# A change to a kernel

A Trainium2 kernel in raw Bass. Each change is traced through the code before it is run; then its result is given, and at the end why.

## The inputs

From the reference program:

~~~python
kernel_name = 'mk_adj_resnorm_d1_adj_r2_fb9445'
_drawn_inputs = setup_inputs
def setup_inputs(seed: int=0):
    np.random.seed(seed)
    _w = jnp.asarray
    def _rec_inputs():
        import jax
        import jax.numpy as jnp
        _gk = jax.random.key(seed)
        x = -9.806e-05 + 1 * jax.random.normal(jax.random.fold_in(_gk, 1), (4096, 64), jnp.float32)
        _w = (1.0 + jnp.arange(4096, dtype=jnp.float32)) ** (-0.5)
        _w = _w / _w.mean()
        _pij = jnp.clip(0.000488281 * _w[:, None] * _w[None, :], 0.0, 1.0)
        _a = jax.random.uniform(jax.random.fold_in(_gk, 2), (4096, 4096)) < _pij
        adj = _a.astype(jnp.int32)
        return (x, adj)
    x, adj = _rec_inputs()
    def _L0_gnn_setup():
        import jax, jax.numpy as jnp
        import numpy as np
        ALPHA = 0.2
        NEG_BIG = -9000000000000000.0
        key = jax.random.key(seed)
        k1, k2, k3, k4, k5 = jax.random.split(key, 5)
        N, M, F_in, F_out = (4096, 4096, 64, 64)
        item_embs = jax.random.normal(k1, (N, F_in), dtype=jnp.float32)
        entity_embs = jax.random.normal(k2, (M, F_in), dtype=jnp.float32)
        adj = jax.random.randint(k3, (N, M), 0, 2, dtype=jnp.int32)
        W = jax.random.normal(k4, (F_in, F_out), dtype=jnp.float32)
        a = jax.random.normal(k5, (2 * F_out, 1), dtype=jnp.float32)
        return {'item_embs': item_embs, 'entity_embs': entity_embs, 'adj': adj, 'W': W, 'a': a}
    _L0_gnn_all = _L0_gnn_setup()
    _L0_gnn_in = {k: v for k, v in _L0_gnn_all.items() if k in ('entity_embs', 'W', 'a')}
    del _L0_gnn_all
    return {'x': x, 'adj': adj, 'L0_gnn_entity_embs': _L0_gnn_in['entity_embs'], 'L0_gnn_W': _L0_gnn_in['W'], 'L0_gnn_a': _L0_gnn_in['a']}
def setup_inputs(seed=0):
    import zlib
    import numpy as np
    out = dict(_drawn_inputs(seed))
    spreads = {}
    factors = {}
    for name, (base, spread) in spreads.items():
        noise = np.random.default_rng([zlib.crc32(name.encode()), seed]).standard_normal(out[name].shape)
        drawn = base * np.exp(spread * noise) if base else spread * noise
        out[name] = jnp.asarray(drawn.astype(out[name].dtype))
    for name, factor in factors.items():
        out[name] = (out[name] * factor).astype(out[name].dtype)
    return out
~~~

## The kernel

This version passes the check below. Parts that the changes do not touch are left out, as marked.

~~~python
import numpy as np
import concourse.bass as bass
from concourse import mybir
from contextlib import ExitStack
P = 128
N, M, F = 4096, 4096, 64
SIZES = (4, 6, 8, 8, 6)
T = max(SIZES)
NG = len(SIZES)
TILE0 = [sum(SIZES[:g]) for g in range(NG)]
NT = N // P
NB = M // P
STEPS = NG * NB
PAIRS = STEPS // 2
GROUP_PAIRS = NB // 2
# ... lines 16 to 30 stand in the diff
Q = 32
QUADS = P // Q
ALPHA = 0.2
CLEAR = 120.0
# ... lines 35 to 49 stand in the diff
    def rows(a, g):
        part = a[P * TILE0[g]:P * (TILE0[g] + SIZES[g]), :]
        return part.rearrange("(p t) m -> p t m", p=P)
    ctx = ExitStack()
    with ctx:
        def sb(name, shape, dt):
            return ctx.enter_context(nc.sbuf_tensor(name, shape, dt))
        def ps(name, shape, dt):
            return ctx.enter_context(nc.psum_tensor(name, shape, dt))
        def sem(name):
            return ctx.enter_context(nc.semaphore(name))
        raw = sb("raw", [P, RAWS, T, P * CHUNK], bf16)
# ... lines 62 to 86 stand in the diff
        qneg = sb("qneg", [P, NB], fp32)
        place = sb("place", [P, NB], fp32)
# ... lines 89 to 98 left out
        pcol = sb("pcol", [P, NT], fp32)
# ... lines 100 to 102 left out
        qmin_neg = sb("qmin_neg", [P, 1], fp32)
        qinv = sb("qinv", [P, 1], fp32)
        qstep = sb("qstep", [P, 1], fp32)
        qbase = sb("qbase", [P, 1], fp32)
        empty = sb("empty", [P, NT], fp32)
# ... lines 108 to 134 stand in the diff
        out_done = sem("out_done")
        ident_done = sem("ident_done")
        iota_done = sem("iota_done")
        stack_done = sem("stack_done")
        const_done = sem("const_done")
        wa_mm = sem("wa_mm")
        wa_done = sem("wa_done")
# ... lines 142 to 147 left out
        qg_mm = sem("qg_mm")
        qg_done = sem("qg_done")
# ... lines 150 to 159 stand in the diff
        p_all_mm = sem("p_all_mm")
        shift_step = sem("shift_step")
# ... lines 162 to 168 stand in the diff
        hist_copied = sem("hist_copied")
        spread_mm = sem("spread_mm")
        st_step = sem("st_step")
        d_done = sem("d_done")
        row_mm = sem("row_mm")
        drow_done = sem("drow_done")
        x_done = sem("x_done")
        z_done = sem("z_done")
        w_done = sem("w_done")
        w_used = sem("w_used")
        acc_free = sem("acc_free")
        turn_sums_mm = sem("turn_sums_mm")
# ... lines 181 to 196 stand in the diff
            return P * SIZES[g]
        def half(g):
            return SIZES[g] // 2
        def fourth(g):
            return -(-SIZES[g] // QUADS)
        def fourths(g):
            return [(k, t, min(fourth(g), SIZES[g] - t)) for k, t in enumerate(range(0, SIZES[g], fourth(g)))]
        def features_at(g, t):
            at = P * (t % half(g)) + F * (t // half(g))
            return slice(at, at + F)
        def made_by(s):
            if s < 0:
# ... lines 209 to 232 stand in the diff
            def load(n):
                g, c = divmod(n, NB // CHUNK)
                if n >= RAWS:
# ... lines 236 to 335 stand in the diff
                part = wts[:, i % SLOTS, 0:cols(g)]
# ... lines 337 to 382 stand in the diff
                    s = NB * g + b
                    for j in range(made_by(s - 1), made_by(s)):
# ... lines 385 to 398 stand in the diff
            e_last = e[:, 0:SIZES[NG - 1], :]
            act.activation(e_last, e_last, ACT.Exp).then_inc(last_elu_done, 1)
        @block.vector
        def _(dve):
            dve.memset(onesf[:, :], 1.0).then_inc(const_done, 1)
            dve.memset(mhalf[:, :], -0.5).then_inc(const_done, 1)
            dve.memset(code_bias[:, :], -FLOOR * LN2).then_inc(const_done, 1)
            dve.memset(ent_sb[:, :, F:FA], 1.0).then_inc(const_done, 1)
            dve.wait_ge(const_done, 1)
            dve.wait_ge(w_in, 16)
# ... lines 409 to 425 stand in the diff
                dve.wait_ge(qcol_step, 2)
                dve.tensor_reduce(qm[:, 0:1], qcol[:, :], AX.X, ALU.max).then_inc(qm_done, 1)
                dve.tensor_scalar(qneg[:, :], qcol[:, :], -1.0, None, ALU.mult).then_inc(qcol_step, 1)
                dve.wait_ge(qcol_step, 3)
                dve.tensor_reduce(qm[:, 1:2], qneg[:, :], AX.X, ALU.max).then_inc(qm_done, 1)
                dve.tensor_scalar(q_bend[:, :], qcol[:, :], ALPHA - 1, None, ALU.mult)
            def q_scale():
# ... lines 433 to 439 stand in the diff
                dve.wait_ge(qg_done, 1)
                dve.tensor_tensor(qabs[:, :], qg[:, 0:1], qg[:, 1:2], ALU.max)
                dve.tensor_tensor(qrange[:, :], qg[:, 0:1], qg[:, 1:2], ALU.add).then_inc(q_step, 1)
                dve.wait_ge(q_step, 1)
                dve.tensor_scalar(margin[:, :], qrange[:, :], 0.01, 1e-6, ALU.mult, ALU.add).then_inc(q_step, 1)
# ... lines 445 to 447 left out
                dve.tensor_tensor(qmin_neg[:, :], qg[:, 1:2], margin[:, :], ALU.add)
                dve.scalar_tensor_tensor(qrange[:, :], margin[:, :], 2.0, qrange[:, :], ALU.mult, ALU.add).then_inc(q_step, 1)
                dve.wait_ge(q_step, 4)
                dve.tensor_scalar(qstep[:, :], qrange[:, :], 1.0 / (CODES * SPAN), None, ALU.mult)
# ... lines 452 to 458 stand in the diff
                dve.wait_ge(q_step, 7)
                dve.wait_ge(iota_done, 1)
                dve.tensor_tensor(offs, place[:, :].unsqueeze(2).to_broadcast([P, NB, CODES]),
                                  steps_k[:, :].unsqueeze(1).to_broadcast([P, NB, CODES]), ALU.subtract).then_inc(offs_done, 1)
                dve.wait_ge(offs_done, 1)
                dve.tensor_scalar(offs, offs, 1.0, None, ALU.min).then_inc(offs_done, 1)
                dve.tensor_scalar(steps_key[:, :], steps_k[:, :], SPAN, None, ALU.mult)
                for c in range(2):
# ... lines 467 to 475 stand in the diff
                dve.tensor_reduce(p_all[0:1, :], misc[0:1, 320:320 + P], AX.X, ALU.max).then_inc(p_all_done, 1)
            def find_shift():
                dve.wait_ge(p_all_mm, 1)
                dve.tensor_scalar(reach[:, :], misc[:, 448:449], qg[:, 0:1], 0.0, ALU.add, ALU.max).then_inc(shift_step, 1)
                dve.tensor_scalar(shift[:, :], qg[:, 0:1], ALPHA, CLEAR, ALU.mult, ALU.add).then_inc(shift_step, 1)
# ... lines 481 to 484 left out
            def decode(g):
# ... lines 486 to 488 left out
                found = misc[:, 0:CODES * m].rearrange("p (t k) -> p t k", k=CODES)
                key_of = lambda a: a[:, 0:m, :]
                dve.wait_ge(spread_mm, g + 1)
# ... lines 492 to 502 stand in the diff
                dve.wait_ge(st_step, n + 4)
                dve.tensor_tensor(st[:, 1, 0:m], st[:, 0, 0:m], pcol[:, s], ALU.add).then_inc(st_step, 1)
                dve.wait_ge(st_step, n + 5)
                dve.tensor_scalar(st[:, 2, 0:m], st[:, 1, 0:m], 0.0, 1 - ALPHA, ALU.max, ALU.mult).then_inc(st_step, 1)
                dve.wait_ge(st_step, n + 6)
                dve.scalar_tensor_tensor(st[:, 2, 0:m], st[:, 0, 0:m], ALPHA, st[:, 2, 0:m], ALU.mult, ALU.add).then_inc(st_step, 1)
                dve.wait_ge(st_step, n + 7)
# ... lines 510 to 653 stand in the diff
            def add_hist(j):
                g, pair = divmod(j, GROUP_PAIRS)
                n = P * half(g)
# ... lines 657 to 663 stand in the diff
                    i = 2 * j + k
                    for c in range(2):
                        to = Q * (2 * c + k)
                        ins = pe.matmul(hist[to:to + Q, 0:n], codes[:, i % NB, :], mask[:, i % RING, n * c:n * c + n],
                                        start=(pair == 0), stop=(pair == GROUP_PAIRS - 1))
                ins.then_inc(hist_mm, 1)
# ... lines 670 to 675 stand in the diff
                    ins = pe.matmul(misc[:, 2 * CODES * r:2 * CODES * r + 2 * CODES], hist_sb[:, P * r:P * r + P],
                                    stack[:, :, :].rearrange("p c k -> p (c k)"), start=True, stop=True)
                ins.then_inc(spread_mm, 1)
            def make_row(g):
                pe.wait_ge(d_done, g + 1)
                for t in range(SIZES[g]):
                    ins = pe.transpose(row_ps[:, P * t:P * t + P], dcol[:, t:t + 1].to_broadcast([P, P]), ident[:, :])
                ins.then_inc(row_mm, 1)
# ... lines 684 to 694 stand in the diff
                    for f in range(2):
                        to = F * k + Q * f
                        pe.matmul(acc[0][to:to + Q, 0:n], ent_sb[:, b, Q * f:Q * f + Q], part[:, n * k:n * k + n],
# ... lines 698 to 715 left out
            def turn_back(g):
                if g + 1 < NG:
                    pe.wait_ge(sums_taken, g + 1)
                else:
                    pe.wait_ge(drow_done, NG)
# ... lines 721 to 752 stand in the diff
            for g in range(NG):
                for b in range(NB):
                    s = NB * g + b
# ... lines 756 to 761 stand in the diff
                        turn_back(g - 1)
                    if g + 1 < NG and b == SPREAD_AT:
                        spread_hist(g + 1)
                    if g + 1 < NG and b == ROW_AT:
# ... lines 766 to 777 left out
    parts = [x[P * a:P * (a + n)].reshape(P, n, F).transpose(2, 1, 0).reshape(F, P * n) for a, n in zip(TILE0, SIZES)]
    xT = np.concatenate(parts, axis=1)
    ent_blocks = ent.reshape(NB, P, F).transpose(1, 0, 2)
    turned_in = np.concatenate([ent.T, xT], axis=0)
# ... lines 782 to 791 left out
~~~

## The check

Each version is built for the chip and then run in the instruction-level simulator with its race detector on. The run must end, and the outputs must be finite and agree with the reference within bounds. A version can fail by a data race, a semaphore race, a deadlock, NaN or inf, wrong values, a read of memory that it has not written, or a refusal by the build. The simulator fills memory that was never written with NaN and refuses most reads of bytes that still belong to an earlier tile.

## Change 1, to the kernel above

~~~diff
--- before.py
+++ after.py
@@ -16,15 +16,14 @@
 CHUNK = 8
 CHUNKS = STEPS // CHUNK
 RAWS = 3
-PIECE = 4
 RING = 40
 SLOTS = 5
-XS = 3
+XS = 4
 LAG = 3
-PARTS = 6
 CODES = 32
 SPAN = 128.0
 FLOOR = 100.0
+LIFT = 40.0
 LN2 = 0.6931471805599453
 SUM_BLOCKS = 7
 FA = F + 1
@@ -35,15 +34,16 @@
 EPS = 1e-5
 ACC_AT = 3
 TURN_SUMS_AT = 6
-SUMS_AT = 7
 TURN_BACK_AT = 10
-FEATS_AT = 11
-ELU_AT = 14
+ELU_AT = 15
 HIST_COPY_AT = 27
 SPREAD_AT = 29
 DECODE_AT = 28
 ROW_AT = 31
-DROW_AT = 30
+DROW_AT = 31
+P_ROWS_AT = range(2, 23, 3)
+SUMS_AT = 23
+SUMS_TAKEN_AT = 27
 def attention_layernorm(nc, x, adj, ent_blocks, turned_in, weights_in, out):
     fp32, bf16, i32 = mybir.dt.float32, mybir.dt.bfloat16, mybir.dt.int32
     ALU, ACT, AX = mybir.AluOpType, mybir.ActivationFunctionType, mybir.AxisListType
@@ -62,25 +62,21 @@
         mask = sb("mask", [P, RING, P * T], bf16)
         pb = sb("pb", [P, N], fp32)
         ent_sb = sb("ent_sb", [P, NB, FA], fp32)
-        x_sb = sb("x_sb", [P, T, F], fp32)
+        x_sb = sb("x_sb", [P, NT, F], fp32)
         wts = sb("wts", [P, SLOTS, P * T], fp32)
         xm = sb("xm", [P, XS, P * T], bf16)
         drow = sb("drow", [P, 2, P * T], bf16)
         codes = sb("codes", [P, NB, CODES], bf16)
         ident = sb("ident", [P, P], bf16)
         w_sb = sb("w_sb", [F, 2 * F + 2], fp32)
-        a_rep = sb("a_rep", [F, 2, P], fp32)
-        p_rep = sb("p_rep", [P, P], fp32)
-        wa2_row = sb("wa2_row", [P, F], fp32)
+        wa_row = sb("wa_row", [P, 2, F], fp32)
         onesf = sb("onesf", [P, P], fp32)
         identf = sb("identf", [P, P], fp32)
         stack = sb("stack", [P, 2, CODES], fp32)
         steps_k = sb("steps_k", [P, CODES], fp32)
         steps_key = sb("steps_key", [P, CODES], fp32)
         code_bias = sb("code_bias", [P, 1], fp32)
-        hist_sb = sb("hist_sb", [P, P * T // 2], fp32)
         above = sb("above", [P, T, CODES], fp32)
-        keys = sb("keys", [P, T, CODES], fp32)
         acc_sb = sb("acc_sb", [P, P * T // 2], fp32)
         wsum_sb = sb("wsum_sb", [P, 2 * P], fp32)
         qcol = sb("qcol", [P, NB], fp32)
@@ -108,27 +104,24 @@
         st = sb("st", [P, 4, T], fp32)
         dcol = sb("dcol", [P, T], bf16)
         ent_sum = sb("ent_sum", [P, FA], fp32)
-        h = sb("h", [P, T, FA], fp32)
         e = sb("e", [P, T, F], fp32)
         y = sb("y", [P, T, F], fp32)
         total = sb("total", [P, T], fp32)
-        minus1 = sb("minus1", [P, T], fp32)
         mean = sb("mean", [P, T], fp32)
         var = sb("var", [P, T], fp32)
         rstd = sb("rstd", [P, T], fp32)
         mhalf = sb("mhalf", [P, T], fp32)
-        y_out = sb("y_out", [P, T, F], fp32)
         ent_wa2 = wts[:, 0:2, :].rearrange("p s (b f) -> p (s b) f", f=F)
         offs = wts[:, 2, 0:NB * CODES].rearrange("p (b k) -> p b k", k=CODES)
-        turned = mask[F:2 * F, RING - 8:RING, :].rearrange("p s n -> p (s n)").bitcast(fp32)
+        a_rep = wts[0:F, 4, 0:2 * P].rearrange("f (k m) -> f k m", k=2)
+        hist_sb = acc_sb
+        x_wa1 = mask[:, RING - 8:RING - 4, :].rearrange("p s n -> p (s n)").bitcast(fp32).rearrange("p (t f) -> p t f", f=F)
         pairs = [ps(f"pairs{i}", [P, 2, P * T], bf16) for i in range(2)]
         acc = [ps(f"acc{i}", [P, 512], fp32) for i in range(2)]
         hist = ps("hist", [P, 512], fp32)
         misc = ps("misc", [P, 512], fp32)
         row_ps = misc[:, :].bitcast(bf16)
-        p_bank = [acc[0], acc[1], hist]
         w_in = sem("w_in")
-        x_turned_in = [sem(f"x_turned_in{k}") for k in range(2)]
         ent_in = sem("ent_in")
         adj_in = [sem(f"adj_in{i}") for i in range(RAWS)]
         x_in = sem("x_in")
@@ -150,10 +143,9 @@
         q_step = sem("q_step")
         offs_done = sem("offs_done")
         codes_done = sem("codes_done")
+        pcol_step = sem("pcol_step")
         p_mm = sem("p_mm")
         p_rows = sem("p_rows")
-        pcol_mm = sem("pcol_mm")
-        pcol_done = sem("pcol_done")
         p_top_done = sem("p_top_done")
         p_top_mm = sem("p_top_mm")
         p_all_done = sem("p_all_done")
@@ -162,7 +154,6 @@
         bias_done = sem("bias_done")
         sum_mm = sem("sum_mm")
         sum_done = sem("sum_done")
-        clamp_done = sem("clamp_done")
         pair_mm = sem("pair_mm")
         mask_done = sem("mask_done")
         hist_mm = sem("hist_mm")
@@ -181,16 +172,15 @@
         sums_taken = sem("sums_taken")
         turn_back_mm = sem("turn_back_mm")
         feats_taken = sem("feats_taken")
-        ep_step = sem("ep_step")
+        fin_step = sem("fin_step")
         att_done = sem("att_done")
-        elu_step = sem("elu_step")
         elu_done = sem("elu_done")
+        var_done = sem("var_done")
+        rstd_done = sem("rstd_done")
         y_done = sem("y_done")
         last_step = sem("last_step")
         last_att_done = sem("last_att_done")
         last_elu_done = sem("last_elu_done")
-        last_var_done = sem("last_var_done")
-        last_rstd_done = sem("last_rstd_done")
         last_done = sem("last_done")
         block = ctx.enter_context(nc.Block())
         def cols(g):
@@ -209,24 +199,18 @@
                 return GROUP_PAIRS
             first = NB - (RING - NB)
             return min(PAIRS, (s + RING) // 2 if s >= first else GROUP_PAIRS + GROUP_PAIRS * s // first)
-        def pieces_of(pair):
-            return 2 * pair // PIECE + 1
         @block.sync
         def _(sp):
             sp.dma_start(w_sb[:, :], weights_in).then_inc(w_in, 16)
             sp.dma_start(ent_sb[:, :, 0:F], ent_blocks).then_inc(ent_in, 16)
-            for k in range(2):
-                part = slice(N // 2 * k, N // 2 * (k + 1))
-                sp.dma_start(turned[:, part], turned_in[F:2 * F, part]).then_inc(x_turned_in[k], 16)
-            sp.dma_start(x_sb[:, 0:SIZES[0], :], rows(x, 0)).then_inc(x_in, 16)
+            for g in range(NG):
+                sp.dma_start(x_sb[:, TILE0[g]:TILE0[g] + SIZES[g], :], rows(x, g)).then_inc(x_in, 16)
             for g in range(NG):
                 if g < NG - 1:
                     sp.wait_ge(y_done, g + 1)
                 else:
                     sp.wait_ge(last_done, 1)
-                sp.dma_start(rows(out, g), y_out[:, 0:SIZES[g], :]).then_inc(out_done, 16)
-                if g + 1 < NG:
-                    sp.dma_start(x_sb[:, 0:SIZES[g + 1], :], rows(x, g + 1)).then_inc(x_in, 16)
+                sp.dma_start(rows(out, g), y[:, 0:SIZES[g], :]).then_inc(out_done, 16)
             sp.wait_ge(out_done, 16 * NG)
         @block.gpsimd
         def _(pool):
@@ -236,100 +220,51 @@
                     pool.wait_ge(pair_mm, (n - RAWS + 1) * CHUNK // 2)
                 pool.dma_start(raw[:, n % RAWS, 0:SIZES[g], :],
                                rows(adj, g)[:, :, P * CHUNK * c:P * CHUNK * (c + 1)]).then_inc(adj_in[n % RAWS], 16)
-            chained = [0]
-            def chain(ins):
-                chained[0] += 1
-                ins.then_inc(ep_step, 1)
-                pool.wait_ge(ep_step, chained[0])
-            def add_up(to_sum, src, n):
-                width = F // 2
-                while width:
-                    to = e[:, 0:n, 0:width] if width > 1 else to_sum[:, 0:n].unsqueeze(2)
-                    chain(pool.tensor_tensor(to, src[:, 0:n, 0:width], src[:, 0:n, width:2 * width], ALU.add))
-                    src, width = e, width // 2
-            def finish(g, part):
+            def deviation(g):
                 n = SIZES[g]
-                y_g, e_g, x_gr = y[:, 0:n, :], e[:, 0:n, :], x_sb[:, 0:n, :]
-                small = lambda a: a[:, 0:n]
-                spread = lambda a: a[:, 0:n].unsqueeze(2).to_broadcast([P, n, F])
-                if part == 0:
-                    h_g, none = h[:, 0:n, 0:F], empty[:, TILE0[g]:TILE0[g] + n]
-                    pool.wait_ge(d_done, g + 1)
-                    pool.wait_ge(sum_done, 1)
-                    chain(pool.tensor_tensor(e_g, ent_sum[:, 0:F].unsqueeze(1).to_broadcast([P, n, F]),
-                                             none.unsqueeze(2).to_broadcast([P, n, F]), ALU.mult))
-                    chain(pool.tensor_scalar(small(total), none, float(M), 0.0, ALU.mult, ALU.add))
-                    pool.wait_ge(sums_taken, g + 1)
-                    chain(pool.tensor_tensor(small(total).unsqueeze(2), small(total).unsqueeze(2), h[:, 0:n, F:FA], ALU.add))
-                    chain(pool.tensor_tensor(small(total), small(total), small(minus1), ALU.pow))
-                    pool.wait_ge(feats_taken, g + 1)
-                    chain(pool.tensor_tensor(h_g, h_g, e_g, ALU.add))
-                    pool.wait_ge(x_in, 16 * (g + 1))
-                    chain(pool.tensor_tensor(y_g, h_g, spread(total), ALU.mult))
-                    pool.tensor_tensor(y_g, y_g, x_gr, ALU.add).then_inc(att_done, 1)
-                elif part == 1:
-                    pool.wait_ge(elu_done, g + 1)
-                    chain(pool.tensor_tensor(y_g, y_g, e_g, ALU.add))
-                    chain(pool.tensor_tensor(y_g, y_g, x_gr, ALU.add))
-                elif part == 2:
-                    add_up(mean, y, n)
-                    chain(pool.tensor_scalar(small(mean), small(mean), 1.0 / F, 0.0, ALU.mult, ALU.add))
-                elif part == 3:
-                    chain(pool.tensor_tensor(y_g, y_g, spread(mean), ALU.subtract))
-                    chain(pool.tensor_tensor(e_g, y_g, y_g, ALU.mult))
-                elif part == 4:
-                    add_up(var, e, n)
-                    chain(pool.tensor_scalar(small(var), small(var), 1.0 / F, EPS, ALU.mult, ALU.add))
-                    chain(pool.tensor_tensor(small(rstd), small(var), small(mhalf), ALU.pow))
-                else:
-                    if g >= 1:
-                        pool.wait_ge(out_done, 16 * g)
-                    pool.tensor_tensor(y_out[:, 0:n, :], y_g, spread(rstd), ALU.mult).then_inc(y_done, 1)
+                pool.wait_ge(var_done, g + 1)
+                pool.tensor_tensor(rstd[:, 0:n], var[:, 0:n], mhalf[:, 0:n], ALU.pow).then_inc(rstd_done, 1)
             pool.wait_ge(w_in, 16)
             load(0)
             pool.iota(steps_k[:, :], [[1, CODES]], base=0, channel_multiplier=0,
                       allow_small_or_imprecise_dtypes=True).then_inc(iota_done, 1)
             pool.memset(ident[:, :], 0.0).then_inc(ident_done, 1)
             pool.memset(identf[:, :], 0.0).then_inc(ident_done, 1)
-            pool.memset(minus1[:, :], -1.0).then_inc(ident_done, 1)
-            pool.wait_ge(ident_done, 3)
+            pool.wait_ge(ident_done, 2)
             pool.affine_select(out=identf[:, :], in_=identf[:, :], compare_op=ALU.not_equal, fill=1.0,
                                base=0, pattern=[[-1, P]], channel_multiplier=1).then_inc(ident_done, 1)
             pool.affine_select(out=ident[:, :], in_=ident[:, :], compare_op=ALU.not_equal, fill=1.0,
                                base=0, pattern=[[-1, P]], channel_multiplier=1).then_inc(ident_done, 1)
             for n in range(1, RAWS):
                 load(n)
-            parts = []
-            for g in range(NG - 1):
-                first = (g + 1) * (NB // CHUNK) + (RING - NB) // CHUNK + RAWS + 4
-                parts += [(first + part // 2, g, part) for part in range(PARTS)]
+            deviations = 0
             for n in range(RAWS, CHUNKS):
                 load(n)
-                while parts and parts[0][0] <= n:
-                    finish(*parts.pop(0)[1:])
-            for _, g, part in parts:
-                finish(g, part)
-            n = SIZES[NG - 1]
-            pool.wait_ge(last_var_done, 1)
-            pool.tensor_tensor(rstd[:, 0:n], var[:, 0:n], mhalf[:, 0:n], ALU.pow).then_inc(last_rstd_done, 1)
+                if n == 4 * deviations + 13:
+                    deviation(deviations)
+                    deviations += 1
+            for g in range(deviations, NG):
+                deviation(g)
         @block.scalar
         def _(act):
             act.wait_ge(const_done, 2)
             act.activation(rstd[:, :], mhalf[:, :], ACT.Exp)
             def p_row(c):
                 act.wait_ge(p_mm, c + 1)
-                act.activation(pb[:, 512 * c:512 * c + 512], p_bank[c % 3][:, :], ACT.Copy,
-                               scale=1 - ALPHA).then_inc(p_rows, 1)
+                act.activation(pb[:, 512 * c:512 * c + 512], misc[:, :], ACT.Copy, scale=1 - ALPHA).then_inc(p_rows, 1)
             def store_pair(j):
                 i = 2 * j
                 act.wait_ge(pair_mm, j + 1)
                 if i >= RING:
-                    act.wait_ge(x_done, i + 2 - RING)
+                    act.wait_ge(x_done, (i - RING) // 2 + 1)
                 n = cols(i // NB)
-                act.activation(mask[:, i % RING:i % RING + 2, 0:n], pairs[j % 2][:, :, 0:n], ACT.Copy).then_inc(mask_done, 1)
+                act.activation(mask[:, i % RING:i % RING + 2, 0:n], pairs[j % 2][:, :, 0:n], ACT.Relu,
+                               scale=2.0 ** LIFT).then_inc(mask_done, 1)
             def copy_hist(g):
                 n = P * half(g)
                 act.wait_ge(hist_mm, GROUP_PAIRS * (g + 1))
+                if g >= 2:
+                    act.wait_ge(turn_back_mm, g - 1)
                 act.activation(hist_sb[:, 0:n], hist[:, 0:n], ACT.Copy).then_inc(hist_copied, 1)
             def weights(g, b):
                 i = NB * g + b
@@ -337,46 +272,33 @@
                 act.wait_ge(z_done, i + 1)
                 act.activation(part, part, ACT.Exp, bias=q_bias[:, b:b + 1]).then_inc(w_done, 1)
             def elu(g):
-                y_g, e_g = y[:, 0:SIZES[g], :], e[:, 0:SIZES[g], :]
+                e_g = e[:, 0:SIZES[g], :]
                 act.wait_ge(att_done, g + 1)
-                act.activation(e_g, y_g, ACT.Relu, scale=-1.0).then_inc(elu_step, 1)
-                act.wait_ge(elu_step, 2 * g + 1)
-                act.activation(e_g, e_g, ACT.Exp, scale=-1.0).then_inc(elu_step, 1)
-                act.activation(y_g, y_g, ACT.Relu)
-                act.wait_ge(elu_step, 2 * g + 2)
-                act.activation(e_g, e_g, ACT.Copy, bias=-1.0).then_inc(elu_done, 1)
+                act.activation(e_g, e_g, ACT.Exp).then_inc(elu_done, 1)
+            def take_row(g):
+                act.wait_ge(row_mm, g + 1)
+                if g >= 2:
+                    act.wait_ge(x_done, GROUP_PAIRS * (g - 1))
+                act.activation(drow[:, g % 2, 0:cols(g)], row_ps[:, 0:cols(g)], ACT.Copy).then_inc(drow_done, 1)
             def take_acc(g):
                 act.wait_ge(w_used, NB * (g + 1))
                 if g:
                     act.wait_ge(turn_back_mm, g)
+                act.wait_ge(spread_mm, min(g + 2, NG))
                 rows_of_sums = Q * len(fourths(g))
                 act.activation(acc_sb[:, 0:P * half(g)], acc[0][:, 0:P * half(g)], ACT.Copy)
                 act.activation(wsum_sb[0:rows_of_sums, 0:P * fourth(g)], acc[1][0:rows_of_sums, 0:P * fourth(g)],
                                ACT.Copy).then_inc(acc_free, 1)
-            def take_sums(g):
-                act.wait_ge(turn_sums_mm, g + 1)
-                if g:
-                    act.wait_ge(y_done, g)
-                for k, t, n in fourths(g):
-                    ins = act.activation(h[:, t:t + n, F:FA],
-                                         misc[:, 0:QUADS * n].rearrange("p (c k) -> p c k", k=QUADS)[:, :, k:k + 1], ACT.Copy)
-                ins.then_inc(sums_taken, 1)
-            def take_feats(g):
-                act.wait_ge(turn_back_mm, g + 1)
-                m = half(g)
-                for k in range(2):
-                    ins = act.activation(h[:, m * k:m * k + m, 0:F],
-                                         misc[:, 0:P * m].rearrange("p (t f) -> p t f", f=P)[:, :, F * k:F * k + F], ACT.Copy)
-                ins.then_inc(feats_taken, 1)
-            for c in range(8):
-                p_row(c)
-            for j in range(2):
+            for j in range(4):
                 store_pair(j)
             act.wait_ge(offs_done, 2)
             act.activation(codes[:, :, :], offs, ACT.Exp, bias=code_bias[:, :], scale=SPAN * LN2).then_inc(codes_done, 1)
-            for j in range(2, GROUP_PAIRS):
+            for j in range(4, GROUP_PAIRS):
                 store_pair(j)
+                if j == 10:
+                    p_row(0)
             copy_hist(0)
+            take_row(0)
             act.wait_ge(bias_done, 1)
             for g in range(NG):
                 for b in range(NB):
@@ -385,14 +307,14 @@
                         store_pair(j)
                     if g and b == ACC_AT:
                         take_acc(g - 1)
-                    if g and b == SUMS_AT:
-                        take_sums(g - 1)
-                    if g and b == FEATS_AT:
-                        take_feats(g - 1)
+                    if g == 0 and b in P_ROWS_AT:
+                        p_row(1 + P_ROWS_AT.index(b))
                     if g and b == ELU_AT:
                         elu(g - 1)
                     if g + 1 < NG and b == HIST_COPY_AT:
                         copy_hist(g + 1)
+                    if g + 1 < NG and b == DROW_AT:
+                        take_row(g + 1)
                     weights(g, b)
             take_acc(NG - 1)
             act.wait_ge(last_att_done, 1)
@@ -409,17 +331,11 @@
             dve.tensor_tensor(a_rep[:, :, :], onesf[0:F, :].unsqueeze(1).to_broadcast([F, 2, P]),
                               w_sb[:, 2 * F:2 * F + 2].unsqueeze(2).to_broadcast([F, 2, P]), ALU.mult).then_inc(rep_done, 1)
             dve.wait_ge(wa_mm, 1)
-            dve.tensor_copy(p_rep[F:2 * F, :], acc[0][F:2 * F, 0:P]).then_inc(wa_done, 1)
-            dve.tensor_copy(wa2_row[:, :], acc[0][:, 2 * P:2 * P + F]).then_inc(wa_done, 1)
-            dve.wait_ge(wa_done, 2)
-            def clamp(k):
-                n, part = divmod(k, CHUNK // PIECE)
-                dve.wait_ge(adj_in[n % RAWS], 16 * (n // RAWS + 1))
-                piece = raw[:, n % RAWS, 0:SIZES[n // (NB // CHUNK)], P * PIECE * part:P * PIECE * (part + 1)]
-                dve.tensor_scalar(piece, piece, 1.0, 0.0, ALU.min, ALU.max).then_inc(clamp_done, 1)
+            dve.tensor_copy(wa_row[:, :, :], acc[0][:, 0:2 * F].rearrange("p (k f) -> p k f", f=F)).then_inc(wa_done, 1)
+            dve.wait_ge(wa_done, 1)
             def q_columns():
                 dve.wait_ge(ent_in, 16)
-                dve.tensor_tensor(ent_wa2[:, :, :], ent_sb[:, :, 0:F], wa2_row[:, :].unsqueeze(1).to_broadcast([P, NB, F]),
+                dve.tensor_tensor(ent_wa2[:, :, :], ent_sb[:, :, 0:F], wa_row[:, 1, :].unsqueeze(1).to_broadcast([P, NB, F]),
                                   ALU.mult).then_inc(qcol_step, 1)
                 dve.wait_ge(qcol_step, 1)
                 dve.tensor_reduce(qcol[:, :], ent_wa2[:, :, :], AX.X, ALU.add).then_inc(qcol_step, 1)
@@ -433,7 +349,7 @@
                 dve.wait_ge(qm_mm, 1)
                 dve.tensor_reduce(q_two[:, :], misc[0:2, 0:P], AX.X, ALU.max).then_inc(q_two_done, 1)
                 dve.wait_ge(q_two_done, 1)
-                dve.wait_ge(ident_done, 4)
+                dve.wait_ge(ident_done, 3)
                 dve.tensor_scalar(q_diag[:, :], identf[0:2, 0:2], q_two[:, :], None, ALU.mult).then_inc(q_diag_done, 1)
                 dve.wait_ge(qg_mm, 1)
                 dve.tensor_copy(qg[:, :], misc[:, P:P + 2]).then_inc(qg_done, 1)
@@ -452,7 +368,7 @@
                 dve.tensor_scalar(qrange[:, :], qrange[:, :], 1.0 / CODES, None, ALU.mult).then_inc(q_step, 1)
                 dve.wait_ge(q_step, 5)
                 dve.reciprocal(qinv[:, :], qrange[:, :])
-                dve.scalar_tensor_tensor(qbase[:, :], qstep[:, :], FLOOR - 127.0, qmin_neg[:, :], ALU.mult,
+                dve.scalar_tensor_tensor(qbase[:, :], qstep[:, :], FLOOR - LIFT - 127.0, qmin_neg[:, :], ALU.mult,
                                          ALU.subtract).then_inc(q_step, 1)
                 dve.wait_ge(q_step, 6)
                 dve.tensor_scalar(place[:, :], qcol[:, :], qmin_neg[:, :], qinv[:, :], ALU.add, ALU.mult).then_inc(q_step, 1)
@@ -467,9 +383,12 @@
                     dve.tensor_tensor(stack[:, c, :], identf[:, 2 * Q * c:2 * Q * c + Q], identf[:, 2 * Q * c + Q:2 * Q * c + 2 * Q],
                                       ALU.add).then_inc(stack_done, 1)
             def p_columns():
-                dve.wait_ge(pcol_mm, 1)
-                dve.tensor_copy(pcol[:, :], misc[:, 256:256 + NT]).then_inc(pcol_done, 1)
-                dve.wait_ge(pcol_done, 1)
+                dve.wait_ge(x_in, 16 * NG)
+                dve.tensor_tensor(x_wa1[:, :, :], x_sb[:, :, :], wa_row[:, 0, :].unsqueeze(1).to_broadcast([P, NT, F]),
+                                  ALU.mult).then_inc(pcol_step, 1)
+                dve.wait_ge(pcol_step, 1)
+                dve.tensor_reduce(pcol[:, :], x_wa1[:, :, :], AX.X, ALU.add).then_inc(pcol_step, 1)
+                dve.wait_ge(pcol_step, 2)
                 dve.tensor_reduce(p_top[:, :], pcol[:, :], AX.X, ALU.max).then_inc(p_top_done, 1)
             def p_highest():
                 dve.wait_ge(p_top_mm, 1)
@@ -492,11 +411,11 @@
                 dve.scalar_tensor_tensor(key_of(above), found, 0.0, steps_key[:, :].unsqueeze(1).to_broadcast([P, m, CODES]),
                                          ALU.is_gt, ALU.mult).then_inc(st_step, 1)
                 dve.wait_ge(st_step, n + 1)
-                dve.scalar_tensor_tensor(key_of(keys), found.bitcast(i32), 2.0 ** -23, key_of(above), ALU.mult,
+                dve.scalar_tensor_tensor(key_of(above), found.bitcast(i32), 2.0 ** -23, key_of(above), ALU.mult,
                                          ALU.add).then_inc(st_step, 1)
                 dve.wait_ge(st_step, n + 2)
                 dve.tensor_reduce(st[:, 3, 0:m].rearrange("p (c r) -> p r c", c=2),
-                                  key_of(keys).rearrange("p (r c) k -> p r c k", c=2), AX.X, ALU.max).then_inc(st_step, 1)
+                                  key_of(above).rearrange("p (r c) k -> p r c k", c=2), AX.X, ALU.max).then_inc(st_step, 1)
                 dve.wait_ge(st_step, n + 3)
                 dve.tensor_scalar(empty[:, s], st[:, 3, 0:m], 1.0, None, ALU.is_le)
                 dve.tensor_scalar(st[:, 0, 0:m], st[:, 3, 0:m], qstep[:, :], qbase[:, :], ALU.mult, ALU.add).then_inc(st_step, 1)
@@ -510,144 +429,166 @@
                 if g:
                     dve.wait_ge(row_mm, g)
                 dve.tensor_scalar(dcol[:, 0:m], st[:, 2, 0:m], -1.0, shift[:, :], ALU.mult, ALU.add).then_inc(d_done, 1)
-            def take_row(g):
-                dve.wait_ge(row_mm, g + 1)
-                if g >= 2:
-                    dve.wait_ge(x_done, NB * (g - 1))
-                dve.tensor_copy(drow[:, g % 2, 0:cols(g)], row_ps[:, 0:cols(g)]).then_inc(drow_done, 1)
-            def masked(i):
+            def masked(j):
+                i = 2 * j
                 g, n = i // NB, cols(i // NB)
-                dve.wait_ge(mask_done, i // 2 + 1)
+                dve.wait_ge(mask_done, j + 1)
                 dve.wait_ge(drow_done, g + 1)
                 if i >= XS:
-                    dve.wait_ge(z_done, i - XS + 1)
-                dve.tensor_tensor(xm[:, i % XS, 0:n], mask[:, i % RING, 0:n], drow[:, g % 2, 0:n], ALU.mult).then_inc(x_done, 1)
+                    dve.wait_ge(z_done, i - XS + 2)
+                dve.tensor_tensor(xm[:, i % XS:i % XS + 2, 0:n], mask[:, i % RING:i % RING + 2, 0:n],
+                                  drow[:, g % 2, 0:n].unsqueeze(1).to_broadcast([P, 2, n]), ALU.min).then_inc(x_done, 1)
             def exponents(g, b):
                 i, n = NB * g + b, cols(g)
                 if i >= SLOTS:
                     dve.wait_ge(w_used, i - SLOTS + 1)
-                dve.wait_ge(x_done, i + 1)
+                dve.wait_ge(x_done, i // 2 + 1)
                 dve.scalar_tensor_tensor(wts[:, i % SLOTS, 0:n], pb[:, P * TILE0[g]:P * TILE0[g] + n], q_bend[:, b:b + 1],
                                          xm[:, i % XS, 0:n], ALU.max, ALU.add).then_inc(z_done, 1)
-            def finish_last():
-                g, n = NG - 1, SIZES[NG - 1]
-                y_g, e_g, x_gr = y[:, 0:n, :], e[:, 0:n, :], x_sb[:, 0:n, :]
+            fin = [0]
+            def fin_wait():
+                dve.wait_ge(fin_step, fin[0])
+            def fin_inc(ins):
+                fin[0] += 1
+                ins.then_inc(fin_step, 1)
+            def totals(g, sums):
+                k, c, n = len(fourths(g)), fourth(g), SIZES[g]
+                order = lambda a: a.rearrange("p (k c) -> p k c", c=c)
+                dve.wait_ge(turn_sums_mm, g + 1)
+                ins = dve.scalar_tensor_tensor(order(total[:, 0:n]), order(empty[:, TILE0[g]:TILE0[g] + n]), float(M),
+                                               sums[:, 0:QUADS * c].rearrange("p (c k) -> p k c", k=QUADS)[:, 0:k, :],
+                                               ALU.mult, ALU.add)
+                ins.then_inc(sums_taken, 1)
+                dve.wait_ge(sums_taken, g + 1)
+                fin_inc(dve.reciprocal(total[:, 0:n], total[:, 0:n]))
+            def features(g):
+                dve.wait_ge(turn_back_mm, g + 1)
+                dve.wait_ge(sum_done, 1)
+                if g:
+                    dve.wait_ge(out_done, 16 * g)
+                for t in range(SIZES[g]):
+                    row = TILE0[g] + t
+                    ins = dve.scalar_tensor_tensor(y[:, t, :], ent_sum[:, 0:F], empty[:, row:row + 1],
+                                                   misc[:, features_at(g, t)], ALU.mult, ALU.add)
+                ins.then_inc(feats_taken, 1)
+                dve.wait_ge(feats_taken, g + 1)
+            def finish(g, part):
+                n = SIZES[g]
+                y_g, e_g, x_gr = y[:, 0:n, :], e[:, 0:n, :], x_sb[:, TILE0[g]:TILE0[g] + n, :]
                 spread = lambda a: a[:, 0:n].unsqueeze(2).to_broadcast([P, n, F])
-                chained = [0]
-                def chain(ins):
-                    chained[0] += 1
-                    ins.then_inc(last_step, 1)
-                    dve.wait_ge(last_step, chained[0])
-                dve.wait_ge(y_done, g)
-                dve.wait_ge(turn_sums_mm, g + 1)
-                for k, t0, m in fourths(g):
-                    for c in range(m):
-                        t, row, at = t0 + c, TILE0[g] + t0 + c, QUADS * c + k
-                        dve.scalar_tensor_tensor(h[:, t, F:FA], ent_sum[:, F:FA], empty[:, row:row + 1],
-                                                 hist[:, at:at + 1], ALU.mult, ALU.add)
-                dve.wait_ge(turn_back_mm, g + 1)
-                for t in range(n):
-                    row = TILE0[g] + t
-                    ins = dve.scalar_tensor_tensor(h[:, t, 0:F], ent_sum[:, 0:F], empty[:, row:row + 1],
-                                                   misc[:, features_at(g, t)], ALU.mult, ALU.add)
-                chain(ins)
-                chain(dve.reciprocal(total[:, 0:n], h[:, 0:n, F]))
-                dve.wait_ge(x_in, 16 * (g + 1))
-                chain(dve.tensor_tensor(y_g, h[:, 0:n, 0:F], spread(total), ALU.mult))
-                chain(dve.tensor_tensor(y_g, y_g, x_gr, ALU.add))
-                dve.tensor_scalar(e_g, y_g, 0.0, None, ALU.min).then_inc(last_att_done, 1)
-                chain(dve.scalar_tensor_tensor(y_g, y_g, 0.0, x_gr, ALU.max, ALU.add))
-                dve.wait_ge(last_elu_done, 1)
-                chain(dve.scalar_tensor_tensor(y_g, e_g, -1.0, y_g, ALU.add, ALU.add))
-                chain(dve.tensor_reduce(mean[:, 0:n], y_g, AX.X, ALU.add))
-                chain(dve.scalar_tensor_tensor(y_g, spread(mean), -1.0 / F, y_g, ALU.mult, ALU.add))
-                chain(dve.tensor_tensor(e_g, y_g, y_g, ALU.mult))
-                chain(dve.tensor_reduce(var[:, 0:n], e_g, AX.X, ALU.add))
-                dve.tensor_scalar(var[:, 0:n], var[:, 0:n], 1.0 / F, EPS, ALU.mult, ALU.add).then_inc(last_var_done, 1)
-                dve.wait_ge(last_rstd_done, 1)
-                dve.wait_ge(out_done, 16 * g)
-                dve.tensor_tensor(y_out[:, 0:n, :], y_g, spread(rstd), ALU.mult).then_inc(last_done, 1)
+                if part == 0:
+                    totals(g, misc if g + 1 < NG else hist)
+                elif part == 1:
+                    features(g)
+                elif part == 2:
+                    fin_wait()
+                    fin_inc(dve.tensor_tensor(y_g, y_g, spread(total), ALU.mult))
+                elif part == 3:
+                    fin_wait()
+                    fin_inc(dve.tensor_tensor(y_g, y_g, x_gr, ALU.add))
+                elif part == 4:
+                    fin_wait()
+                    dve.tensor_scalar(e_g, y_g, 0.0, None, ALU.min).then_inc(att_done, 1)
+                    fin_inc(dve.scalar_tensor_tensor(y_g, y_g, 0.0, x_gr, ALU.max, ALU.add))
+                elif part == 5:
+                    fin_wait()
+                    dve.wait_ge(elu_done, g + 1)
+                    fin_inc(dve.scalar_tensor_tensor(y_g, e_g, -1.0, y_g, ALU.add, ALU.add))
+                elif part == 6:
+                    fin_wait()
+                    fin_inc(dve.tensor_reduce(mean[:, 0:n], y_g, AX.X, ALU.add))
+                elif part == 7:
+                    fin_wait()
+                    fin_inc(dve.scalar_tensor_tensor(y_g, spread(mean), -1.0 / F, y_g, ALU.mult, ALU.add))
+                elif part == 8:
+                    fin_wait()
+                    fin_inc(dve.tensor_tensor(e_g, y_g, y_g, ALU.mult))
+                elif part == 9:
+                    fin_wait()
+                    fin_inc(dve.tensor_reduce(var[:, 0:n], e_g, AX.X, ALU.add))
+                elif part == 10:
+                    fin_wait()
+                    dve.tensor_scalar(var[:, 0:n], var[:, 0:n], 1.0 / F, EPS, ALU.mult, ALU.add).then_inc(var_done, 1)
+                else:
+                    dve.wait_ge(rstd_done, g + 1)
+                    dve.tensor_tensor(y_g, y_g, spread(rstd), ALU.mult).then_inc(
+                        y_done if g + 1 < NG else last_done, 1)
             q_columns()
             q_scale()
-            clamped = [0]
-            def clamp_to(pair):
-                while clamped[0] < min(pieces_of(pair), STEPS // PIECE):
-                    clamp(clamped[0])
-                    clamped[0] += 1
-            clamp_to(3)
             p_columns()
-            clamp_to(5)
             p_highest()
-            clamp_to(7)
             find_shift()
-            dve.wait_ge(sum_mm, 1)
-            dve.tensor_reduce(ent_sum[:, :], acc[1][:, 0:FA * SUM_BLOCKS].rearrange("p (b f) -> p f b", f=FA),
-                              AX.X, ALU.add).then_inc(sum_done, 1)
-            clamp_to(GROUP_PAIRS - 1)
             decode(0)
-            take_row(0)
-            dve.wait_ge(p_rows, 8)
+            dve.wait_ge(p_rows, 1)
             masked(0)
+            fin_at = {7: 0, 11: 1, 12: 2, 13: 3, 14: 4, 17: 5, 18: 6, 19: 7, 20: 8, 21: 9, 22: 10, 25: 11}
             for g in range(NG):
                 for b in range(NB):
                     s = NB * g + b
-                    clamp_to(made_by(s + 2))
+                    if g == 0 and b == SUMS_TAKEN_AT:
+                        dve.wait_ge(sum_mm, 1)
+                        dve.tensor_reduce(ent_sum[:, :], misc[:, 0:FA * SUM_BLOCKS].rearrange("p (b f) -> p f b", f=FA),
+                                          AX.X, ALU.add).then_inc(sum_done, 1)
+                    if g and b in fin_at:
+                        finish(g - 1, fin_at[b])
                     if g + 1 < NG and b == DECODE_AT:
                         decode(g + 1)
-                    if g + 1 < NG and b == DROW_AT:
-                        take_row(g + 1)
-                    if s + 1 < STEPS:
-                        masked(s + 1)
+                    if b % 2 and s + 1 < STEPS:
+                        if b == NB - 1:
+                            dve.wait_ge(p_rows, 8)
+                        masked(s // 2 + 1)
                     exponents(g, b)
-            finish_last()
+            for part in range(12):
+                finish(NG - 1, part)
         @block.tensor
         def _(pe):
             pe.wait_ge(w_in, 16)
             pe.wait_ge(rep_done, 1)
-            pe.matmul(acc[0][:, 0:2 * P], w_sb[:, 0:2 * F], a_rep[:, :, :].rearrange("f k m -> f (k m)"),
-                      start=True, stop=True)
-            pe.matmul(acc[0][:, 2 * P:2 * P + F], a_rep[:, 1, :], w_sb[:, 0:F], start=True, stop=True).then_inc(wa_mm, 1)
-            def p_row(c):
-                if c % 4 == 0:
-                    pe.wait_ge(x_turned_in[c // 4], 16)
-                if c >= 3:
-                    pe.wait_ge(p_rows, c - 2)
-                pe.matmul(p_bank[c % 3][:, :], p_rep[F:2 * F, :], turned[:, 512 * c:512 * c + 512],
-                          start=True, stop=True).then_inc(p_mm, 1)
+            for k in range(2):
+                ins = pe.matmul(acc[0][:, F * k:F * k + F], a_rep[:, k, :], w_sb[:, 0:F], start=True, stop=True)
+            ins.then_inc(wa_mm, 1)
             def q_highest():
                 pe.wait_ge(qm_done, 2)
-                pe.wait_ge(ident_done, 4)
+                pe.wait_ge(ident_done, 3)
                 pe.matmul(misc[0:2, 0:P], qm[:, :], identf[:, :], start=True, stop=True).then_inc(qm_mm, 1)
             def q_to_all():
                 pe.wait_ge(q_diag_done, 1)
                 pe.matmul(misc[:, P:P + 2], onesf[0:2, :], q_diag[:, :], start=True, stop=True).then_inc(qg_mm, 1)
-            def p_columns():
-                for t in range(NT):
-                    ins = pe.matmul(misc[:, 256 + t:257 + t], turned[:, P * t:P * t + P], p_rep[F:2 * F, 0:1],
-                                    start=True, stop=True)
-                ins.then_inc(pcol_mm, 1)
+            def p_row(c):
+                pe.wait_ge(pcol_step, 2)
+                if c == 0:
+                    pe.wait_ge(shift_step, 2)
+                if c == 1:
+                    pe.wait_ge(drow_done, 1)
+                if c:
+                    pe.wait_ge(p_rows, c)
+                for t in range(4):
+                    ins = pe.transpose(misc[:, P * t:P * t + P], pcol[:, 4 * c + t:4 * c + t + 1].to_broadcast([P, P]), identf[:, :])
+                ins.then_inc(p_mm, 1)
             def p_highest():
                 pe.wait_ge(p_top_done, 1)
                 pe.matmul(misc[0:1, 320:320 + P], p_top[:, :], identf[:, :], start=True, stop=True).then_inc(p_top_mm, 1)
             def p_to_all():
                 pe.wait_ge(p_all_done, 1)
                 pe.matmul(misc[:, 448:449], onesf[0:1, :], p_all[0:1, :], start=True, stop=True).then_inc(p_all_mm, 1)
-            def entity_sums():
-                pe.wait_ge(p_rows, 8)
-                pe.wait_ge(ent_in, 16)
-                pe.wait_ge(const_done, 4)
-                for b in range(0, NB, SUM_BLOCKS):
-                    k = min(SUM_BLOCKS, NB - b)
-                    ins = pe.matmul(acc[1][:, 0:FA * k], onesf[:, :], ent_sb[:, b:b + k, :].rearrange("p b f -> p (b f)"),
-                                    start=(b == 0), stop=(b + k >= NB))
-                ins.then_inc(sum_mm, 1)
+            def entity_sums(k):
+                b = SUM_BLOCKS * k
+                n = min(SUM_BLOCKS, NB - b)
+                if k == 0:
+                    pe.wait_ge(p_rows, 8)
+                    pe.wait_ge(const_done, 4)
+                ins = pe.matmul(misc[:, 0:FA * n], onesf[:, :], ent_sb[:, b:b + n, :].rearrange("p b f -> p (b f)"),
+                                start=(b == 0), stop=(b + n >= NB))
+                if b + n >= NB:
+                    ins.then_inc(sum_mm, 1)
             def turn_pair(j):
-                pe.wait_ge(clamp_done, pieces_of(j))
+                n = 2 * j // CHUNK
+                pe.wait_ge(adj_in[n % RAWS], 16 * (n // RAWS + 1))
                 if j >= 2:
                     pe.wait_ge(mask_done, j - 1)
                 for k in range(2):
                     i = 2 * j + k
-                    n, at = i // CHUNK, P * (i % CHUNK)
+                    at = P * (i % CHUNK)
                     for t in range(SIZES[i // NB]):
                         ins = pe.transpose(pairs[j % 2][:, k, P * t:P * t + P], raw[:, n % RAWS, t, at:at + P], ident[:, :])
                 ins.then_inc(pair_mm, 1)
@@ -657,7 +598,6 @@
                 pe.wait_ge(mask_done, j + 1)
                 if j == 0:
                     pe.wait_ge(codes_done, 1)
-                    pe.wait_ge(p_rows, 8)
                 if g and pair == 0:
                     pe.wait_ge(hist_copied, g)
                 for k in range(2):
@@ -670,6 +610,11 @@
             def spread_hist(g):
                 pe.wait_ge(hist_copied, g + 1)
                 pe.wait_ge(stack_done, 2)
+                if g == 0:
+                    pe.wait_ge(shift_step, 3)
+                    pe.wait_ge(p_rows, 1)
+                if g == 1:
+                    pe.wait_ge(sum_done, 1)
                 if g >= 2:
                     pe.wait_ge(feats_taken, g - 1)
                 for r in range(half(g)):
@@ -684,11 +629,8 @@
             def weigh(g, b):
                 i = NB * g + b
                 pe.wait_ge(w_done, i + 1)
-                if b == 0:
-                    if g:
-                        pe.wait_ge(acc_free, g)
-                    else:
-                        pe.wait_ge(sum_done, 1)
+                if b == 0 and g:
+                    pe.wait_ge(acc_free, g)
                 part = wts[:, i % SLOTS, :]
                 n = P * half(g)
                 for k in range(2):
@@ -721,32 +663,24 @@
                 for t in range(half(g)):
                     ins = pe.transpose(misc[:, P * t:P * t + P], acc_sb[:, P * t:P * t + P], identf[:, :])
                 ins.then_inc(turn_back_mm, 1)
-            pe.wait_ge(wa_done, 2)
-            for c in range(5):
-                p_row(c)
             q_highest()
-            for c in range(5, 7):
-                p_row(c)
             q_to_all()
-            p_row(7)
-            pe.wait_ge(ident_done, 5)
-            for j in range(4):
-                turn_pair(j)
-            p_columns()
+            pe.wait_ge(ident_done, 4)
             hists = [0]
             def hist_to(pair):
                 while hists[0] < pair:
                     add_hist(hists[0])
                     hists[0] += 1
-            for j in range(4, GROUP_PAIRS):
+            for j in range(GROUP_PAIRS):
                 turn_pair(j)
                 if j == 5:
                     p_highest()
                 if j == 7:
                     p_to_all()
-                if j == 6:
-                    entity_sums()
-                hist_to(j - 1)
+                if j == 9:
+                    p_row(0)
+                if j >= 4:
+                    hist_to(j - 1)
             hist_to(GROUP_PAIRS)
             spread_hist(0)
             make_row(0)
@@ -756,6 +690,10 @@
                     for j in range(made_by(s - 1), made_by(s)):
                         turn_pair(j)
                     hist_to(made_by(s - 2))
+                    if g == 0 and b in P_ROWS_AT:
+                        p_row(1 + P_ROWS_AT.index(b))
+                    if g == 0 and 0 <= b - SUMS_AT < -(-NB // SUM_BLOCKS):
+                        entity_sums(b - SUMS_AT)
                     if g and b == TURN_SUMS_AT:
                         turn_sums(g - 1)
                     if g and b == TURN_BACK_AT:
~~~

### Trace

1. The hunks in order.
- Constants: PIECE and PARTS go; XS is 4; LIFT is 40; b positions move.
- Buffers: `x_sb` holds all NT tiles; `wa_row` appears; `p_rep`, `keys`, `h`, `y_out`, `minus1` go; `a_rep`, `hist_sb`, `x_wa1` become views of `wts`, `acc_sb`, `mask`.
- Semaphores: `pcol_step`, `fin_step`, `var_done`, `rstd_done` come; `clamp_done`, `ep_step`, `last_var_done` and others go.
- sync: loads all x at once, stores `y`.
- gpsimd: beside the iota, memsets and selects, only loads and `deviation(g)`.
- scalar: `p_row` from `misc`, scaled Relu masks, `take_row`, a one-step `elu`.
- vector: `wa_row`, `p_columns`, paired `masked`, `finish` with 12 parts for every group.
- tensor: transposed p rows, spread-out `entity_sums`, changed waits.

2. Space: `x_sb` grows from 2 to 8 KiB per partition and `xm` by 2 KiB. `hist_sb`, `y_out` and `h` free about 2 KiB each; `a_rep` and `keys` free 1 KiB each; `p_rep` frees 512 B. Growth is nil or negative, so no sum is needed.

3. Do the views fit? P*T is 1024. `x_wa1` takes 4 slots x 1024 bf16 = 2048 fp32 = 32 x 64. Its last read raises `pcol_step` to 2, and `take_row(0)` on scalar follows decode(0), which follows that on vector; slot 32 (pair 16) is stored only after it. `a_rep` uses slot 4 of 5, columns 0:256; its reader raises `wa_mm`, which vector waits on, long before exponents(0, 4) writes the slot.

4. Does `hist_sb = acc_sb` collide? `take_acc(g)` waits `spread_mm` at `min(g + 2, NG)`, so spread_hist(g+1) has read it. `copy_hist(g)` with g = 2 waits `turn_back_mm` 1, so turn_back(0) has read group 0. For copy_hist(1), take_row(0) has already waited `row_mm` 1, which follows spread_hist(0) through `d_done`. Both directions are ordered.

5. Is the lifted arithmetic the same? Mask entries are 0 or 2^40, and the histogram exponent rises by 40; `FLOOR - LIFT - 127.0` subtracts it in `qbase`. Codes reach 2^28, so sums stay near 2^80 at most. `min(mask, drow)` gives drow or 0 for nonnegative drow; the final lines of `find_shift` are left out, so drow's sign is not fully visible. The inputs are already 0 or 1, so the removed clamp alters nothing.

6. Paired `x_done`: masked(j) writes slots i%4 and i%4+1, last read by exponents i-4 and i-3; `z_done >= i - XS + 2 = i - 2` covers both. For i = 40, store_pair waits `x_done` 1, which is masked(0), reading slots 0 and 1. take_row(2) waits 16, all pairs of group 0. At s = 31 masked(16) waits `drow_done` 2; scalar issues take_row(1) before weights(0, 31), needing only steps through 30. No cycle arises.

7. Use of `misc` in group 0: p_row(0) waits `shift_step` 2; spread_hist(0) waits `p_rows` 1; p_row(1) waits `drow_done` 1. P_ROWS_AT is 2, 5, ..., 20, seven rows, so `p_rows` reaches 8 at b = 20. entity_sums runs at b = 23 to 27 and waits for 8; vector takes the sum at b = 27; spread_hist(1) at 29 waits `sum_done`. The removed `ent_in` wait on tensor is covered: q_highest waits `qm_done` 2, which vector raises after its own `ent_in` wait.

8. Prelude cycles: p_row(0) at j = 9 needs find_shift, which needs p_to_all at j = 7, already issued. Scalar's p_row(0) follows store_pair(10), needing turn_pair(10), which needs mask_done 9. It advances. `ident_done` now totals 4 (two memsets, two selects), matching the final wait of 4.

9. gpsimd: deviation(0) follows load(13), deviation(1) load(17), and 2 to 4 come after the loop. load(14) is first needed near s = 74, while `var_done` 1 comes at s = 54. The loads are not starved.

10. `finish` in a middle trip, g - 1 = 0 during group 1: part 0 at b = 7 raises `sums_taken` 1; turn_back(0) at b = 10; features at 11; part 4 at b = 14 raises `att_done` 1; scalar's `elu(0)` at b = 15 waits `att_done` 1 and raises `elu_done` 1; part 5 at 17 waits that. Reuse of `y` is held by `out_done` 16*g in features. `totals` for size 6: fourth 2, k = 3, 3*2 = 6, consistent.

11. The last trip, g = 4, from `for part in range(12): finish(NG - 1, part)`. Part 4 executes `.then_inc(att_done, 1)`, reaching 5. Part 5 executes `dve.wait_ge(elu_done, g + 1)`, which is 5. Who makes the fifth `elu_done`? Scalar's loop calls `elu(g - 1)` only under `if g and b == ELU_AT`, for g = 1 to 4: elu(0) to elu(3), four increments. After the loop, scalar still has the unchanged `take_acc(NG - 1)`, `act.wait_ge(last_att_done, 1)` and an Exp that increments `last_elu_done`.

12. Does anything raise `last_att_done`? Its only incrementer was `.then_inc(last_att_done, 1)` in `finish_last`, and that function is deleted. The new part 4 has no branch for the last group, unlike part 11's `y_done if g + 1 < NG else last_done`. So scalar waits on a semaphore left at 0, and even past it would raise `last_elu_done`, which nobody now awaits.

13. Consequence: vector stops at `elu_done` 5 with 4 present; scalar stops at `last_att_done`; gpsimd's deviation(4) waits `var_done` 5; sync waits `last_done` 1. The output of group 4 is never stored.

14. Ranking: the hang is certain on every schedule. The waits of `turn_sums` lie in left-out lines, but nothing printed shows a race or an illegal operand met earlier. The forecast is a deadlock at the tail of the last group.

Verdict before the run: it deadlocks (chance of passing: 2 in 100).

### Result

The version deadlocked.

~~~text
DeadlockException: Deadlock detected!
simulate(): machine quiescent with 14 timeline(s) still parked — deadlock:
  Core 0: DVE is stuck at I-1880 (TensorScalarPtr, kernel.py:496): elu_done (Sem155) is 4 and must be >= 5. Everything found on this core that adds to it has run; ACT I-711 (Activation, kernel.py:277) is the last in program order.
  Core 0: ACT is stuck at I-752 (Activation, kernel.py:322): last_att_done (Sem160) is 0 and must be >= 1. Nothing found on this core adds to it.
  Core 0: PE is stuck at I-5049 (EventSemaphore, just
~~~

## Trying a fix

Steps 11 and 12 found it: DVE's `elu_done` 4 of 5 is part 5 of the last trip, and ACT's `last_att_done` 0 is the tail left from `finish_last`. The repair can answer the fifth `att_done` with a fifth `elu_done`. PE's line is cut.

~~~diff
--- before.py
+++ after.py
@@ -318,7 +318,5 @@
                     weights(g, b)
             take_acc(NG - 1)
-            act.wait_ge(last_att_done, 1)
-            e_last = e[:, 0:SIZES[NG - 1], :]
-            act.activation(e_last, e_last, ACT.Exp).then_inc(last_elu_done, 1)
+            elu(NG - 1)
         @block.vector
         def _(dve):
~~~

The call `elu(NG - 1)` waits for `att_done` 5, which part 4 raises, and raises `elu_done` to 5. Then `var_done`, `rstd_done` and `last_done` follow in turn. The Exp stays in place on the same six tiles of `e`, so no space or new access comes in. The remaining risk is numeric: the lifted masks and the `min` with `drow` have not yet been compared with the reference, and the final lines of `find_shift` are left out. Chance of passing: 88 in 100.

The patched version passed the check.

The run confirms the cure: the last trip completes and the outputs agree with the reference, which answers the numeric risk named in the forecast for these inputs only (the patched version was not run on a chip). The patch adds no order beyond the handshake of the other groups and gives up nothing of the change. The declarations of `last_step`, `last_att_done` and `last_elu_done` are left in place, unused.

## Why change 1 failed

A wait ends only if enough increments can reach it: the printed code sets both counts, so no schedule could have helped. Before the change the two tails were partners: `finish_last` raised the semaphore that scalar's tail awaited, and then waited for the one that scalar raised. The Trainium skill's page on debugging hangs lists unsatisfiable semaphore waits among the causes of a hang, so a chip would hang too (not run).

The trace in hindsight. The forecast was right, and steps 11 and 12 decided it. Step 9 holds when recounted: the deviations inside the load loop fall at loads 13 and 17, and pair 56, the first of load 14, is turned at s = 74, after `var_done` 1 at s = 54. Step 5 left the sign of `drow` open because lines of `find_shift` are left out, and step 14 left open the waits of `turn_sums`. The patched version changes neither and passes, which settles both for the check with these inputs. The trace named no second fault, and none showed.

To carry over. When a special tail for the last loop trip is merged into the general path on one engine, count each semaphore's increments against the final wait value on every partner engine, and look for waits whose only incrementer was in the deleted code.
